# A change to a kernel

A Trainium2 kernel in raw Bass. Each change is traced through the code before it is run; then its result is given, and at the end why.

## The inputs

From the reference program:

~~~python
kernel_name = 'mk_seq_postln_d2_jaxref_r4_2f2ebc'
~~~

The reference program's inputs, by name, type and shape:

~~~text
L0_attn_x: float32 [8, 512, 256]
L0_attn_past_kv: float32 [16, 16, 16]
L0_attn_W_qkv: float32 [256, 768]
L0_attn_gn_weight: float32 [16]
L0_attn_gn_bias: float32 [16]
L0_ffn_W_fc: float32 [1024, 256]
L0_ffn_ln_w: float32 [1024]
L0_ffn_ln_b: float32 [1024]
L0_ffn_W_proj: float32 [256, 1024]
L1_attn_Wq: float32 [256, 256]
L1_attn_Wk: float32 [256, 256]
L1_attn_Wv: float32 [256, 256]
L1_attn_lambda_params: float32 [4]
L1_attn_g1: float32 [256]
L1_attn_g2: float32 [16]
L1_attn_g3: float32 [256]
L1_attn_W1: float32 [256, 256]
L1_attn_W2: float32 [256, 256]
L1_ffn_w_router: float32 [256, 8]
L1_ffn_wi: float32 [8, 256, 1024]
L1_ffn_wo: float32 [8, 1024, 256]
~~~

## The kernel

This version passes the check below. Parts that the changes do not touch are left out, as marked.

~~~python
from contextlib import ExitStack
import numpy as np
import concourse.bass as bass
from concourse import mybir
F32 = mybir.dt.float32
F32R = mybir.dt.float32r
BF16 = mybir.dt.bfloat16
I32 = mybir.dt.int32
U32 = mybir.dt.uint32
ALU = mybir.AluOpType
ACT = mybir.ActivationFunctionType
AX = mybir.AxisListType
P = 128
BATCH, SEQ, DIM = 8, 512, 256
TOKENS = BATCH * SEQ
TILES = TOKENS // P
TPB = SEQ // P
KD = DIM // P
HEADS, HD = 16, 16
HPK = P // HD
HID = 1024
NH = HID // P
LN_EPS = 1e-5
# ... lines 24 to 29 left out
GROUPS = UNIT // P
HALF = 64
RING = 3
RUN = 4
ROWS4 = DIM // RUN
EXPERTS, CAP, TOPK, MGROUPS = 8, 160, 2, 2
TPG = TILES // MGROUPS
# ... lines 37 to 43 stand in the diff
    gamma = 1.0 - 2.0 ** (-5.0 - np.arange(HEADS, dtype=np.float64))
    p = np.arange(P)
    parts = {}
# ... lines 47 to 61 left out
    parts["first"] = np.tile(EXPERTS - np.arange(EXPERTS), (P, 1))
    parts["firsthalf"] = (p % HD < HD // 2).astype(np.float64)[:, None]
    parts["sums"] = np.stack([(p // 32 % 2 == k) / (32.0 * HID) for k in range(2)], 1)
    parts["rmseps"] = np.full((P, 1), RMS_EPS)
# ... lines 66 to 72 stand in the diff
    at, where = 0, {}
    for name, a in parts.items():
        where[name] = (at, a.shape[1])
        at += a.shape[1]
    return np.concatenate([a for a in parts.values()], 1).astype(np.float32), where
LAYER0_CONSTS = ("block", "decay", "qdecay", "kdecay", "tiledecay", "even", "odd")
# ... lines 79 to 81 left out
class Signal:
    def __init__(self, net, ctx, name, head=0):
        self.sem = ctx.enter_context(net.nc.semaphore(name))
        self.head = head
        net.signals.append(self.sem)
        if head:
            net.nc.sync.sem_inc(self.sem, head)
    def after(self, count):
        return count + self.head
class Steps:
    def __init__(self, sem):
        self.sem, self.base, self.k = sem, 0, 0
    def done(self, more=0):
        self.k += more
        return self.base + self.k
    def enter(self, i, per):
        self.entry, self.per = self.base + self.k, per
        self.base, self.k = self.entry + i * per, 0
    def leave(self, times):
        assert self.k == self.per, (self.k, self.per)
        self.base, self.k = self.entry + times * self.per, 0
class Net:
    def __init__(self, nc, ctx, args):
        self.nc, self.args, self.ctx = nc, args, ctx
        self.sb = lambda name, shape, dt=F32: ctx.enter_context(nc.sbuf_tensor(name, shape, dt))
        self.passed = ctx.enter_context(nc.semaphore("passed"))
        self.passed_act = ctx.enter_context(nc.semaphore("passed_act"))
        self.passed_pool = ctx.enter_context(nc.semaphore("passed_pool"))
        self.x_res = self.sb("x_res", [P, TILES, DIM])
        self.w1T = self.sb("w1T", [P, KD, DIM])
        self.w2T = self.sb("w2T", [P, KD, DIM])
# ... lines 113 to 122 stand in the diff
        for name, (at, n) in WHERE.items():
# ... lines 124 to 140 left out
        self.signals = []
        self.par_in, self.g_in, self.wr_in = (Signal(self, ctx, n) for n in ("par_in", "g_in", "wr_in"))
        self.signals = []
# ... lines 144 to 146 left out
def retention(net, ctx):
    nc, a = net.nc, net.args
    def sb(name, shape, dt=F32):
        return ctx.enter_context(nc.sbuf_tensor("r_" + name, shape, dt))
# ... lines 151 to 157 stand in the diff
    rT, yT, square = sb("rT", [P, KD, SEQ]), sb("yT", [P, KD, SEQ]), sb("square", [P, P])
    xin = [sb(f"xin{i}", [P, DIM]) for i in range(4)]
    two = range(2)
# ... lines 161 to 191 left out
    xT_ready = sig("xT_ready")
# ... lines 193 to 217 left out
    rstd_ready = sig("rstd_ready")
# ... lines 219 to 225 stand in the diff
        with sp.Fori(0, BATCH) as b:
            for t in range(TPB):
                sp.wait_ge(x_turned.sem, x_turned.after(b * TPB + (t + 1 - 4)))
                sp.wait_ge(x_kept.sem, x_kept.after(b * TPB + (t + 1 - 4)))
                sp.dma_start(xin[t][:, :], x_rows[bass.ds(b * TPB + t, 1), :, :].rearrange("a p d -> (a p) d"))\
                    .then_inc(x_in[t].sem, 16)
    @block.gpsimd
    def _(pool):
# ... lines 234 to 250 left out
        steps = Steps(pool_step.sem)
# ... lines 252 to 469 left out
        steps = Steps(dve_step.sem)
# ... lines 471 to 516 left out
        scale, shift, tmp = (gaff[:, j, :] for j in range(3))
# ... lines 518 to 539 left out
        def add_rows(b, t):
            i = b * TPB + t
            dve.wait_ge(back_made.sem, back_made.after(i + 1))
            dve.wait_ge(x_kept.sem, x_kept.after(i + 1))
            dve.tensor_tensor(y1[t][:, :], pB[t % 2], flat(i), ALU.add).then_inc(back_taken.sem, 1)
            dve.wait_ge(back_taken.sem, back_taken.after(i + 1))
            dve.bn_stats(bst[:, t, :], y1[t][:, :]).then_inc(steps.sem, 1)
            dve.wait_ge(steps.sem, steps.done(1))
            dve.sem_inc(net.passed, 1)
            dve.bn_aggr(mv[:, t, :], bst[:, t, :]).then_inc(mv_ready.sem, 1)
        def norm_rows(b, t):
            i = b * TPB + t
            dve.wait_ge(rstd_ready.sem, rstd_ready.after(i + 1))
            dve.tensor_scalar(flat(i), y1[t][:, :], mv[:, t, 0:1], rstd[:, t:t + 1], ALU.subtract, ALU.mult)
# ... lines 554 to 585 left out
def rstd_of(pool, steps, out, var, eps, net, scale=1.0):
    pool.sem_inc(net.passed_pool, 1)
    pool.tensor_scalar(out, var, scale, eps, ALU.mult, ALU.add).then_inc(steps.sem, 1)
    pool.wait_ge(steps.sem, steps.done(1))
    return pool.tensor_tensor(out, out, net.table["minushalf"][:, 0:out.shape[1]], ALU.pow)
def batches(eng, body, steps=None, per=0):
# ... lines 592 to 602 left out
class Phase:
    def __init__(self, net, ctx, prefix):
        self.net, self.ctx, self.prefix = net, ctx, prefix
    def sb(self, name, shape, dt=F32):
        return self.ctx.enter_context(self.net.nc.sbuf_tensor(f"{self.prefix}_{name}", shape, dt))
# ... lines 608 to 614 stand in the diff
    raw_fc = ph.sb("raw_fc", [P, NH, DIM])
    raw_pj = ph.sb("raw_pj", [P, KD, HID])
# ... lines 617 to 628 left out
    sums, total, quant, turned, taken, step = (ph.sig(n) for n in ("sums", "total", "quant", "turned", "taken", "step"))
# ... lines 630 to 632 left out
        banks.append(([(sq[n], m, k) for k in range(KD) for m in range(KD)], dst))
# ... lines 634 to 647 left out
    block = ctx.enter_context(nc.Block())
# ... lines 649 to 666 left out
        for dst, src in ((net.gnw, "L0_attn_gn_weight"), (net.gnb, "L0_attn_gn_bias")):
# ... lines 668 to 679 left out
    def _(act):
        for n in range(SQUARES):
            dst = banks[n][1]
            act.wait_ge(turned.sem, turned.after(n + 1))
            nc.scalar.activation(dst, shaped(bank_of(n), dst), ACT.Copy).then_inc(taken_act.sem, 1)
    @block.vector
    def _(dve):
        steps = Steps(step.sem)
# ... lines 688 to 701 left out
        for j, raw in enumerate((raw_fc, raw_pj)):
# ... lines 703 to 727 left out
        for n, (blocks, _) in enumerate(banks):
# ... lines 729 to 746 left out
def ternary_ffn(net, ctx):
    nc = net.nc
    ph = Phase(net, ctx, "f")
    two, four = range(2), range(4)
# ... lines 751 to 754 left out
# ... lines 755 to 761 stand in the diff
    pS = ph.ps("pS", [P, SEQ])
    pB = pS[:, 0:TPB * 2].rearrange("p (t s) -> p t s", s=2)
    turned, xh_ready, xl_ready = (ph.sig(n) for n in ("turned", "xh_ready", "xl_ready"))
    up_made, gelued, high, split, squared = ph.sig("up_made"), ph.sig("gelued", 2), ph.sig("high"), ph.sig("split", NH), ph.sig("squared")
    down_made, y_taken = ph.sig("down_made", 4), ph.sig("y_taken", 2 * TPB)
    summed, sums_kept, sums_made, sums_taken = ph.sig("summed", 2), ph.sig("sums_kept"), ph.sig("sums_made"), ph.sig("sums_taken")
# ... lines 768 to 783 stand in the diff
# ... lines 784 to 786 left out
            mm.then_inc(turned.sem, 1)
# ... lines 788 to 876 left out
    def _(pool):
        steps = Steps(pool_step.sem)
        def inner(b):
            pool.wait_ge(var_ready.sem, var_ready.after(b + 1))
            rstd_of(pool, steps, rs[:, :], var[:, :], LN_EPS, net).then_inc(rs_ready.sem, 1)
        def outer(b):
            pool.wait_ge(rows_ready.sem, rows_ready.after(b + 1))
            rstd_of(pool, steps, yrs[:, :], ymv[:, :, 1], LN_EPS, net).then_inc(yrs_ready.sem, 1)
            pool.wait_ge(yrs_ready.sem, yrs_ready.after(b + 1))
            mean_square = net.q_rs[:, b * TPB:(b + 1) * TPB]
            pool.tensor_tensor(mean_square, yrs[:, :], yrs[:, :], ALU.mult).then_inc(steps.sem, 1)
            pool.wait_ge(steps.sem, steps.done(1))
            pool.tensor_tensor(mean_square, mean_square, ymv[:, :, 1], ALU.mult).then_inc(steps.sem, 1)
            pool.wait_ge(steps.sem, steps.done(1))
            rstd_of(pool, steps, mean_square, mean_square, RMS_EPS, net).then_inc(q_rs_ready.sem, 1)
        for b in range(BATCH):
            inner(b)
            outer(b)
# ... lines 895 to 901 stand in the diff
        def low_part(b, c):
            n = NH * b + c
            dve.wait_ge(high.sem, high.after(n + 1))
# ... lines 905 to 941 left out
        def norm(b):
            dve.wait_ge(yrs_ready.sem, yrs_ready.after(b + 1))
            for t in range(TPB):
                ins = dve.tensor_scalar(net.x_res[:, b * TPB + t, :], y[:, t, :], ymv[:, t, 0:1], yrs[:, t:t + 1], ALU.subtract, ALU.mult)
            ins.then_inc(steps.sem, 1)
            dve.wait_ge(steps.sem, steps.done(1))
# ... lines 948 to 968 left out
def attention_inputs(net, ctx):
    nc, a = net.nc, net.args
    ph = Phase(net, ctx, "q")
    two = range(2)
    held = lambda name, shape, dt=F32: net.projections.enter_context(nc.sbuf_tensor(name, shape, dt))
    net.ring = [held(f"t_ring{i}", [P, GROUPS * HEADS // RUN, HALF * RUN]) for i in range(RING)]
    net.q = [held(f"t_q{i}", [P, HEADS, HALF]) for i in two]
    own, net.signals = net.signals, []
    net.ring_zeroed = Signal(net, net.projections, "ring_zeroed")
    net.ring_in = [Signal(net, net.projections, f"ring_in{i}") for i in range(RING)]
    net.q_in = [Signal(net, net.projections, f"q_in{i}") for i in two]
    net.signals = own
# ... lines 981 to 992 left out
    pE = [ph.ps(f"pE{i}", [P, SEQ]) for i in range(4)]
    pV = [ph.ps(f"pV{i}", [P, SEQ]) for i in two]
    lam_ready, exp_lam = (ph.sig(n) for n in ("lam_ready", "exp_lam"))
    xn_ready, turned, xT_ready = (ph.sig(n, 1) for n in ("xn_ready", "turned", "xT_ready"))
    e_made, e_taken, v_made = ph.sig("e_made"), ph.sig("e_taken", 4), ph.sig("v_made")
    item_ready = ph.sig("item_ready", 6)
    stored = [ph.sig(f"stored{n}", 16) for n in range(3)]
# ... lines 1000 to 1006 stand in the diff
        for b in range(BATCH):
            for n in range(3):
                sp.wait_ge(item_ready.sem, item_ready.after(ITEMS * b + KD * (n + 1)))
                if n == 0:
                    sp.dma_start(net.q_dram[:, b * SEQ:(b + 1) * SEQ].rearrange("(k p) t -> p k t", p=P), res_q).then_inc(stored[n].sem, 16)
# ... lines 1012 to 1087 left out
        steps = Steps(step.sem)
# ... lines 1089 to 1091 left out
        def norm(b, p):
            if not isinstance(b, int) or b >= 2:
                dve.wait_ge(turned.sem, turned.after(b - 1))
                dve.sem_inc(net.passed, 1)
            for t in range(TPB):
                ins = dve.tensor_scalar(xn[p][:, t, :], tile_of(net, b * TPB + t), net.q_rs[:, bass.ds(b * TPB + t, 1)], None, ALU.mult)
            ins.then_inc(xn_ready.sem, 1)
# ... lines 1099 to 1137 left out
        first = (m // 2 * GROUPS + j) * P + m % 2 * HALF
        src = net.q_dram.rearrange("(h e) t -> e h t", e=HD)[:, :, first:first + HALF]
        sp.dma_start(net.q[m % 2][j * HD:(j + 1) * HD, :, :], src).then_inc(net.q_in[m % 2].sem, 16)
def load_diagonal(net, sp, part, m, i):
    runs = HEADS // RUN
    for j in range(GROUPS):
        first = ((m // 2 * GROUPS + j) * P + m % 2 * HALF) * RUN
        src = net.kv_dram[part].rearrange("(a p) t -> p a t", p=HD)[:, :, first:first + HALF * RUN]
# ... lines 1146 to 1150 left out
def per_token_attention(net, ctx):
    nc, a = net.nc, net.args
    ph = Phase(net, ctx, "t")
    two = range(2)
# ... lines 1155 to 1171 left out
        ph.sig(n, 4) for n in ("a_made", "a_taken", "t_made", "t_taken", "o_made", "o_taken", "u_made", "u_taken"))
    w_made, w_squared, w_scaled, summed = (ph.sig(n, 2) for n in ("w_made", "w_squared", "w_scaled", "summed"))
# ... lines 1174 to 1180 stand in the diff
        for m in range(1, CHUNKS):
            if m >= 2:
                sp.wait_ge(a_made.sem, a_made.after(SETS * (m - 1)))
                load_queries(net, sp, m)
                sp.wait_ge(o_made.sem, o_made.after(SETS * (m - 1)))
                load_keys(net, sp, m)
            sp.wait_ge(a_made.sem, a_made.after(SETS * m))
            load_values(net, sp, m)
    @block.tensor
    def _(pe):
# ... lines 1191 to 1295 left out
        steps = Steps(step.sem)
# ... lines 1297 to 1372 left out
def attention_mlp_and_route(net, ctx):
    nc, a = net.nc, net.args
    ph = Phase(net, ctx, "m")
    net.wi = [net.sb(f"wi{i}", [P, KD, HID]) for i in range(2)]
    net.wo = [net.sb(f"wo{i}", [P, NH, DIM]) for i in range(2)]
    own, net.signals = net.signals, []
# ... lines 1379 to 1384 stand in the diff
    ac = ph.sb("ac", [P, TPB, DIM])
# ... lines 1386 to 1390 left out
    yst, ymv, yrs = ph.sb("yst", [P, TPB, 6]), ph.sb("ymv", [P, TPB, 2]), ph.sb("yrs", [P, TPB])
# ... lines 1392 to 1397 left out
    copied, turned, aT_ready = (ph.sig(n) for n in ("copied", "turned", "aT_ready"))
    h_made, gelued, y_made, y_taken = ph.sig("h_made"), ph.sig("gelued"), ph.sig("y_made", 2), ph.sig("y_taken", 2)
    s_ready, mv_ready, yrs_ready, xn_ready = (ph.sig(n) for n in ("s_ready", "mv_ready", "yrs_ready", "xn_ready"))
    z_turned, xT_ready, l_made, l_taken = ph.sig("z_turned", 2), ph.sig("xT_ready", 1), ph.sig("l_made", 1), ph.sig("l_taken", 1)
    step, pool_step = ph.sig("step"), ph.sig("pool_step")
    lg = net.lg
    pr, s8, tmp = ph.sb("pr", [P, TILES, EXPERTS]), ph.sb("s8", [P, TILES, EXPERTS]), ph.sb("tmp", [P, TILES, EXPERTS])
    m1 = ph.sb("m1", [P, TILES])
# ... lines 1406 to 1413 stand in the diff
    slots, sources = (route[:, at - KEPT:at - KEPT + n] for at, n in (WHERE["slots"], WHERE["sources"]))
# ... lines 1415 to 1420 stand in the diff
        body(0, False, True)
        with eng.Fori(1, GB) as b:
# ... lines 1423 to 1425 left out
            if steps:
# ... lines 1427 to 1444 stand in the diff
        def base(b):
            pool.wait_ge(y_taken.sem, y_taken.after(2 * b))
            pool.sem_inc(net.passed_pool, 1)
# ... lines 1448 to 1465 left out
    def _(pe):
# ... lines 1467 to 1509 left out
        def count(g, kept):
            pe.wait_ge(mask_ready.sem, mask_ready.after(g + 1))
            pe.wait_ge(l_taken.sem, l_taken.after(kept))
            chosen = mask[:, g, :, :, :].rearrange("p k t e -> p (k t) e")
            pe.matmul(pC, tri[:, :], chosen.rearrange("p n e -> p (n e)"), start=True, stop=False, skip_group_check=True)
            for n in range(PAIRS - 1):
                behind = PAIRS - 1 - n
# ... lines 1517 to 1519 left out
        def ids(g):
            if g == 0:
                pe.wait_ge(xT_ready.sem, xT_ready.after(2 * BATCH))
            pe.wait_ge(given_ready.sem, given_ready.after(g + 1))
            for n in range(PAIRS):
# ... lines 1525 to 1532 stand in the diff
                turn_x(b - 1, 0)
            if behind:
# ... lines 1535 to 1554 left out
    def _(act):
# ... lines 1556 to 1594 left out
        all_batches(act, body)
# ... lines 1596 to 1601 stand in the diff
        def rows(b):
# ... lines 1603 to 1616 left out
        def norm(b):
            dve.wait_ge(yrs_ready.sem, yrs_ready.after(b + 1))
            dve.wait_ge(z_turned.sem, z_turned.after(2 * b))
            for t in range(TPB):
                ins = dve.tensor_scalar(xn[:, t, :], y[:, t, :], ymv[:, t, 0:1], yrs[:, t:t + 1], ALU.subtract, ALU.mult)
            ins.then_inc(xn_ready.sem, 1)
            for t in range(TPB):
                ins = dve.tensor_scalar(tile_of(net, b * TPB + t), y[:, t, :], ymv[:, t, 0:1], yrs[:, t:t + 1], ALU.subtract, ALU.mult)
            ins.then_inc(x_kept.sem, 1)
            dve.wait_ge(x_kept.sem, x_kept.after(b + 1))
# ... lines 1627 to 1629 left out
        def choose(g):
# ... lines 1631 to 1646 left out
            for k in range(TOPK):
# ... lines 1648 to 1658 left out
                if k < TOPK - 1:
                    dve.scalar_tensor_tensor(out=prg, in0=chosen, scalar=-2.0, in1=prg, op0=ALU.mult, op1=ALU.add).then_inc(steps.sem, 1)
                    dve.wait_ge(steps.sem, steps.done(1))
            dve.sem_inc(mask_ready.sem, 1)
        def give(g):
# ... lines 1664 to 1670 stand in the diff
                .then_inc(p_taken.sem, 1)
            dve.wait_ge(p_taken.sem, p_taken.after(g + 1))
# ... lines 1673 to 1694 stand in the diff
            dve.wait_ge(steps.sem, steps.done(1))
            dve.tensor_copy(net.y_id[:, g, :], idf[:, 1, 0, :])
            dve.tensor_copy(net.y_id[mine, 2, :], idf[mine, 1, 1, :]).then_inc(steps.sem, 1)
# ... lines 1698 to 1707 left out
        for src, dst in ((net.table["tri"], tri), (net.table["ones"], ones)):
# ... lines 1709 to 1717 left out
# ... lines 1718 to 1723 stand in the diff
    sp.dma_start(net.wo[p][:, :, :], a["L1_ffn_wo"][bass.ds(e, 1), :, :].rearrange("a (k p) n -> p (a k) n", p=P)).then_inc(net.w_in[p].sem, 16)
def fetch_rows(net, pool, e, r):
    n = RTILES[r][1]
# ... lines 1727 to 1739 stand in the diff
    yo = [ph.sb(f"yo{i}", [P, 3, DIM]) for i in two]
# ... lines 1741 to 1750 stand in the diff
    def in_pairs(eng, body, steps=None, per=0):
        with eng.Fori(0, EXPERTS // 2 - 1) as i:
# ... lines 1753 to 1756 left out
            if steps:
# ... lines 1758 to 1770 stand in the diff
            if r == 1:
                pool.wait_ge(d_dve.sem, d_dve.after(e + 1))
# ... lines 1773 to 1793 stand in the diff
# ... lines 1794 to 1796 left out
            for k in range(KD):
                for r, (r0, n) in enumerate(RTILES):
# ... lines 1799 to 1805 stand in the diff
                    pe.wait_ge(h_split.sem, h_split.after(NH * e + c - 3))
                terms = [(w, x, k) for w, x in ((wih, xh), (wih, xl), (wil, xh)) for k in range(KD)]
                for j, (w, x, k) in enumerate(terms):
                    mm = pe.matmul(pH[c % 4][:, :], w[:, k, c * P:(c + 1) * P], x[p][:, k, :], start=(j == 0), stop=(j == len(terms) - 1))
# ... lines 1810 to 1816 stand in the diff
                    pe.wait_ge(d_act.sem, d_act.after(2 * e + 1))
                elif later(e, 1):
                    if r == 0:
                        pe.wait_ge(d_act.sem, d_act.after(2 * e))
                    else:
                        pe.wait_ge(d_dve.sem, d_dve.after(e))
                terms = [(h, w, c) for h, w in ((hh, woh), (hh, wol), (hl, woh)) for c in range(NH)]
                for j, (h, w, c) in enumerate(terms):
# ... lines 1825 to 1830 stand in the diff
        def wi_part(e, p):
            act.wait_ge(w_in[p].sem, w_in[p].after(16 * (e - p) + 32))
            if later(e, 1):
                act.wait_ge(h_made.sem, h_made.after(NH * e))
            nc.scalar.activation(wih[:, :, :], wi[p][:, :, :], ACT.Copy).then_inc(wi_high.sem, 1)
        def wo_part(e, p):
            if later(e, 1):
                act.wait_ge(d_made.sem, d_made.after(3 * e))
            nc.scalar.activation(woh[:, :, :], wo[p][:, :, :], ACT.Copy).then_inc(wo_high.sem, 1)
        def body(e, p, behind):
            if later(e, 1):
                act.wait_ge(d_made.sem, d_made.after(3 * e))
            for c in range(NH):
                act.wait_ge(h_made.sem, h_made.after(NH * e + c + 1))
# ... lines 1845 to 1867 stand in the diff
            for k in range(KD):
                ins = dve.tensor_copy(xh[p][:, k, :], pX[k][:, :])
            ins.then_inc(step.sem, 1)
            dve.wait_ge(step.sem, step.after(e + 1))
# ... lines 1872 to 1874 left out
        def body(e, p, behind):
            for c in range(NH):
                dve.wait_ge(h_high.sem, h_high.after(NH * e + c + 1))
                dve.scalar_tensor_tensor(out=hl[:, c, :], in0=pH[c % 4][:, :], scalar=0.0, in1=hh[:, c, :],
                                         op0=ALU.max, op1=ALU.subtract).then_inc(h_split.sem, 1)
                if c == 3 and later(e, 1):
                    wo_part(e, p)
# ... lines 1882 to 1981 stand in the diff
            with ExitStack() as ctx:
                done = ctx.enter_context(nc.semaphore("shown"))
                block = ctx.enter_context(nc.Block())
                src = net.att_res if shown == "att" else net.x_res
                @block.sync
                def _(sp):
                    sp.dma_start(out.rearrange("b (t p) d -> p (b t) d", p=P), src[:, :, :]).then_inc(done, 16)
                    sp.wait_ge(done, 16)
# ... lines 1990 to 2003 left out
~~~

## The check

Each version is built for the chip and then run in the instruction-level simulator with its race detector on. The run must end, and the outputs must be finite and agree with the reference within bounds. A version can fail by a data race, a semaphore race, a deadlock, NaN or inf, wrong values, a read of memory that it has not written, or a refusal by the build. The simulator fills memory that was never written with NaN and refuses most reads of bytes that still belong to an earlier tile.

## Change 1, to the kernel above

~~~diff
--- before.py
+++ after.py
@@ -37,7 +37,8 @@
 ROWS = MGROUPS * CAP
 SLOTS = EXPERTS * ROWS
 RTILES = [(0, 128), (128, 128), (256, 64)]
-NOWHERE = TOPK * TOKENS
+NOWHERE = TOKENS
+WORDS = 6
 SPARE = CAP - P
 PAIRS = TOPK * TPG
 def constant_table(names, of_them):
@@ -66,7 +67,7 @@
     parts["minushalf"] = np.full((P, HEADS), -0.5)
     parts["slots"] = np.tile(np.arange(CAP) + 1, (P, 1))
     group, k, t = np.meshgrid(np.arange(MGROUPS), np.arange(TOPK), np.arange(TPG), indexing="ij")
-    of_tile = np.stack([0 * t, (group * TPG + t) * P, k * TOKENS - NOWHERE], -1)
+    of_tile = np.stack([0 * t, (group * TPG + t) * P, 0 * t - NOWHERE], -1)
     of_row = np.array([1, 0, 0])
     parts["sources"] = of_tile.reshape(1, -1) + p[:, None] * np.tile(of_row, TOPK * MGROUPS * TPG)[None, :]
     parts = {name: a for name, a in parts.items() if (name in names) == of_them}
@@ -113,10 +114,11 @@
         self.q_dram = nc.dram_tensor("q_dram", [DIM, TOKENS], F32).ap()
         self.kv_dram = nc.dram_tensor("kv_dram", [2, ROWS4, TOKENS * RUN], F32).ap()
         self.x_dram = nc.dram_tensor("x_dram", [TOKENS, DIM], F32).ap()
-        self.y_dram = nc.dram_tensor("y_dram", [TOPK * TOKENS, DIM], F32).ap()
+        self.sum_dram = nc.dram_tensor("sum_dram", [TOKENS, DIM], F32).ap()
         self.att_res = self.sb("att_res", [P, TILES, DIM])
         self.lg = self.sb("lg", [P, TILES, EXPERTS])
         self.gates = self.sb("gates", [P, TOPK, TILES])
+        self.slot_gate = self.sb("slot_gate", [P, 3, EXPERTS])
         self.x_id, self.y_id = self.sb("x_id", [P, 3, EXPERTS], U32), self.sb("y_id", [P, 3, EXPERTS], U32)
         self.const = self.sb("const", [P, KEPT])
         self.table = {}
@@ -151,7 +153,7 @@
     def ps(name, shape):
         return ctx.enter_context(nc.psum_tensor("r_" + name, shape, F32))
     def sig(name, head=0):
-        return Signal(net, ctx, "r_" + name, head)
+        return Signal(net, net.short, "r_" + name, head)
     w, pkv_raw, w_in = net.w, net.pkv_raw, net.w0_in
     pkv = sb("pkv", [P, KD, P])
     gnw, gnb, gn_in = net.gnw, net.gnb, net.gn_in
@@ -219,7 +221,6 @@
     pool_step = sig("pool_step")
     dve_step = sig("dve_step")
     x_rows = a["L0_attn_x"].rearrange("b (t p) d -> (b t) p d", p=P)
-    nc.all_engine_barrier()
     block = ctx.enter_context(nc.Block())
     @block.sync
     def _(sp):
@@ -608,7 +609,7 @@
     def ps(self, name, shape):
         return self.ctx.enter_context(self.net.nc.psum_tensor(f"{self.prefix}_{name}", shape, F32))
     def sig(self, name, head=0):
-        return Signal(self.net, self.ctx, f"{self.prefix}_{name}", head)
+        return Signal(self.net, self.net.short, f"{self.prefix}_{name}", head)
 def prepare(net, ctx):
     nc, a = net.nc, net.args
     ph = Phase(net, ctx, "w")
@@ -755,7 +756,6 @@
     y, xb = ph.sb("y", [P, TPB, DIM]), ph.sb("xb", [P, TPB, DIM])
     both, var, rs, shift = ph.sb("both", [P, TPB, 2]), ph.sb("var", [P, TPB]), ph.sb("rs", [P, TPB]), ph.sb("shift", [P, TPB])
     yst, ymv, yrs = ph.sb("yst", [P, TPB, 6]), ph.sb("ymv", [P, TPB, 2]), ph.sb("yrs", [P, TPB])
-    zero_row, zero_ready, zeroed = ph.sb("zero_row", [P, DIM]), ph.sig("zero_ready"), ph.sig("zeroed")
     pX = ph.ps("pX", [P, SEQ])
     pH = [ph.ps(f"pH{i}", [P, SEQ]) for i in two]
     pY = [[ph.ps(f"pY{i}{h}", [P, 2, DIM]) for h in two] for i in two]
@@ -768,16 +768,7 @@
     var_ready, rs_ready, rows_ready, yrs_ready = (ph.sig(n) for n in ("var_ready", "rs_ready", "rows_ready", "yrs_ready"))
     q_rs_ready = ph.sig("q_rs_ready", 1)
     step, pool_step = ph.sig("step"), ph.sig("pool_step")
-    nc.all_engine_barrier()
     block = ctx.enter_context(nc.Block())
-    @block.sync
-    def _(sp):
-        sp.wait_ge(zero_ready.sem, zero_ready.after(1))
-        y_rows = net.y_dram.rearrange("(q a p) d -> q p a d", p=P, q=4)
-        for q in range(4):
-            sp.dma_start(y_rows[q], zero_row[:, :].rearrange("p (a d) -> p a d", a=1).broadcast_to([P, TOPK * TILES // 4, DIM]))\
-                .then_inc(zeroed.sem, 16)
-        sp.wait_ge(zeroed.sem, zeroed.after(64))
     @block.tensor
     def _(pe):
         def turn(b, k):
@@ -895,7 +886,6 @@
     @block.vector
     def _(dve):
         steps = Steps(step.sem)
-        dve.memset(zero_row[:, :], 0.0).then_inc(zero_ready.sem, 1)
         def low(b, k):
             dve.wait_ge(xh_ready.sem, xh_ready.after(2 * b + k + 1))
             dve.tensor_tensor(xl[b % 2][:, k, :], pX[:, :], xh[b % 2][:, k, :], ALU.subtract).then_inc(xl_ready.sem, 1)
@@ -1000,7 +990,6 @@
     step, nothing_ready = ph.sig("step"), ph.sig("nothing_ready")
     nothing = ph.sb("nothing", [P, 1])
     ITEMS = 3 * KD
-    nc.all_engine_barrier()
     block = ctx.enter_context(nc.Block())
     @block.sync
     def _(sp):
@@ -1174,7 +1163,6 @@
     root_ready, scaled, es_ready, er_ready, done = (ph.sig(n) for n in ("root_ready", "scaled", "es_ready", "er_ready", "done"))
     row_squared, step = ph.sig("row_squared"), ph.sig("step")
     att = net.att_res
-    nc.all_engine_barrier()
     block = ctx.enter_context(nc.Block())
     @block.sync
     def _(sp):
@@ -1379,6 +1367,9 @@
     net.w_in = [Signal(net, net.ctx, f"w_in{i}") for i in range(2)]
     net.xr = [net.sb(f"xr{i}", [P, 3, DIM]) for i in range(2)]
     net.x_in = [Signal(net, net.ctx, f"x_in{i}") for i in range(2)]
+    net.wih, net.wil = (net.sb(n, [P, KD, HID], F32R) for n in ("wih", "wil"))
+    net.woh, net.wol = (net.sb(n, [P, NH, DIM], F32R) for n in ("woh", "wol"))
+    net.w_split = Signal(net, net.ctx, "w_split")
     net.signals = own
     two = range(2)
     wr = net.wr
@@ -1406,8 +1397,9 @@
     big = [P, MGROUPS, TOPK, TPG, EXPERTS]
     mask, pos = ph.sb("mask", big, BF16), ph.sb("pos", [P, PAIRS, EXPERTS])
     posk = ph.sb("posk", [P, MGROUPS, PAIRS])
-    hot = [ph.sb(f"hot{g}", [P, PAIRS, CAP], BF16) for g in two]
-    given = ph.sb("given", [P, MGROUPS, PAIRS, 3, EXPERTS], BF16)
+    hot = ph.sb("hot", [P, PAIRS, CAP], BF16)
+    given = ph.sb("given", [P, MGROUPS, PAIRS, WORDS, EXPERTS], BF16)
+    gate_parts, gate_rest = ph.sb("gate_parts", [P, 3, PAIRS], BF16), ph.sb("gate_rest", [P, PAIRS])
     tri, ones = ph.sb("tri", [P, P], BF16), ph.sb("ones", [P, P], BF16)
     idf = ph.sb("idf", [P, 2, 2, EXPERTS])
     route, route_in = ph.sb("route", [P, CONSTS.shape[1] - KEPT]), ph.sig("route_in")
@@ -1415,6 +1407,7 @@
     pI = [pZ, pX[:, 0, :]]
     shifted, exped, mask_ready, p_made, p_taken = (ph.sig(n) for n in ("shifted", "exped", "mask_ready", "p_made", "p_taken"))
     given_ready, hot_ready, ids_made, x_id_ready = (ph.sig(n) for n in ("given_ready", "hot_ready", "ids_made", "x_id_ready"))
+    w_high, sum_out = ph.sig("w_high"), ph.sig("sum_out")
     x_kept, x_out, tables_ready = ph.sig("x_kept"), ph.sig("x_out"), ph.sig("tables_ready")
     GB = BATCH // MGROUPS
     def all_batches(eng, body, steps=None, per=0):
@@ -1427,18 +1420,19 @@
                 steps.leave(GB - 1)
         for b in range(GB, BATCH):
             body(b, True, b < BATCH - 1)
-    nc.all_engine_barrier()
-    block = ctx.enter_context(nc.Block())
+    block = ctx.enter_context(nc.Block(no_gpsimd_drain=True))
     @block.sync
     def _(sp):
         for e in range(2):
             load_expert(net, sp, e, e)
         sp.dma_start(route[:, :], a["consts"][:, KEPT:]).then_inc(route_in.sem, 16)
-        x_rows = net.x_dram.rearrange("(b t p) d -> b p t d", p=P, t=TPB)
+        x_rows, sum_rows = (d.rearrange("(b t p) d -> b p t d", p=P, t=TPB) for d in (net.x_dram, net.sum_dram))
         for b in range(BATCH):
             sp.wait_ge(x_kept.sem, x_kept.after(b + 1))
             sp.dma_start(x_rows[b], net.x_res[:, b * TPB:(b + 1) * TPB, :]).then_inc(x_out.sem, 16)
+            sp.dma_start(sum_rows[b], net.x_res[:, b * TPB:(b + 1) * TPB, :]).then_inc(sum_out.sem, 16)
         sp.wait_ge(x_out.sem, x_out.after(16 * BATCH))
+        sp.wait_ge(sum_out.sem, sum_out.after(16 * BATCH))
     @block.gpsimd
     def _(pool):
         steps = Steps(pool_step.sem)
@@ -1525,8 +1519,8 @@
                 if n % 8 == 0:
                     pe.wait_ge(hot_ready.sem, hot_ready.after(4 * g + n // 8 + 1))
                 what = given[:, g, n, :, :].rearrange("p v e -> p (v e)")
-                pe.matmul(pI[g][:, 0:24], hot[g][:, n, 0:P], what, start=(n == 0), stop=(n == PAIRS - 1), skip_group_check=True)
-                mm = pe.matmul(pI[g][:, 24:48], hot[g][:, n, SPARE:CAP], what, start=False, stop=(n == PAIRS - 1), skip_group_check=True)
+                pe.matmul(pI[g][:, 0:WORDS * EXPERTS], hot[:, n, 0:P], what, start=(n == 0), stop=(n == PAIRS - 1), skip_group_check=True)
+                mm = pe.matmul(pI[g][:, WORDS * EXPERTS:2 * WORDS * EXPERTS], hot[:, n, SPARE:CAP], what, start=False, stop=(n == PAIRS - 1), skip_group_check=True)
             mm.then_inc(ids_made.sem, 1)
         def body(b, before, behind):
             if before:
@@ -1596,6 +1590,9 @@
         take_x(BATCH - 1, 0)
         take_x(BATCH - 1, 1)
         exp(1)
+        act.wait_ge(net.w_in[0].sem, net.w_in[0].after(32))
+        nc.scalar.activation(net.wih[:, :, :], net.wi[0][:, :, :], ACT.Copy).then_inc(w_high.sem, 1)
+        nc.scalar.activation(net.woh[:, :, :], net.wo[0][:, :, :], ACT.Copy).then_inc(w_high.sem, 1)
     @block.vector
     def _(dve):
         steps = Steps(step.sem)
@@ -1664,7 +1661,21 @@
             chosen = mask[:, g, :, :, :].rearrange("p k t (a e) -> p (k t) a e", a=1).broadcast_to([P, PAIRS, 3, EXPERTS])
             what = sources[:, g * PAIRS * 3:(g + 1) * PAIRS * 3].rearrange("p (n v a) -> p n v a", v=3, a=1)
             dve.wait_ge(mask_ready.sem, mask_ready.after(g + 1))
-            dve.tensor_tensor(given[:, g, :, :, :], chosen, what.broadcast_to([P, PAIRS, 3, EXPERTS]), ALU.mult).then_inc(given_ready.sem, 1)
+            dve.tensor_tensor(given[:, g, :, 0:3, :], chosen, what.broadcast_to([P, PAIRS, 3, EXPERTS]), ALU.mult)
+            gate = net.gates[:, :, g * TPG:(g + 1) * TPG]
+            rest = gate_rest[:, :].rearrange("p (k t) -> p k t", k=TOPK)
+            parts = [gate_parts[:, i, :].rearrange("p (k t) -> p k t", k=TOPK) for i in range(3)]
+            dve.tensor_copy(parts[0], gate).then_inc(steps.sem, 1)
+            dve.wait_ge(steps.sem, steps.done(1))
+            dve.tensor_tensor(rest, gate, parts[0], ALU.subtract).then_inc(steps.sem, 1)
+            dve.wait_ge(steps.sem, steps.done(1))
+            dve.tensor_copy(parts[1], rest).then_inc(steps.sem, 1)
+            dve.wait_ge(steps.sem, steps.done(1))
+            dve.tensor_tensor(parts[2], rest, parts[1], ALU.subtract).then_inc(steps.sem, 1)
+            dve.wait_ge(steps.sem, steps.done(1))
+            each = gate_parts[:, :, :].rearrange("p v (n a) -> p n v a", a=1).broadcast_to([P, PAIRS, 3, EXPERTS])
+            dve.tensor_tensor(given[:, g, :, 3:6, :], chosen, each, ALU.mult).then_inc(given_ready.sem, 1)
+            dve.wait_ge(given_ready.sem, given_ready.after(g + 1))
         def place(g):
             dve.wait_ge(p_made.sem, p_made.after(g + 1))
             dve.tensor_tensor(pos[:, :, :].rearrange("p n e -> p (n e)"), pC, mask[:, g, :, :, :].rearrange("p k t e -> p (k t e)"), ALU.mult)\
@@ -1673,22 +1684,27 @@
             dve.tensor_reduce(posk[:, g, :], pos[:, :, :], AX.X, ALU.add).then_inc(steps.sem, 1)
             dve.wait_ge(steps.sem, steps.done(1))
         def one_hot(g):
+            if g:
+                dve.wait_ge(ids_made.sem, ids_made.after(g))
             numbers = slots.rearrange("p (a c) -> p a c", a=1).broadcast_to([P, 8, CAP])
             for q in range(4):
                 places = posk[:, g, 8 * q:8 * q + 8].rearrange("p (n a) -> p n a", a=1).broadcast_to([P, 8, CAP])
-                dve.tensor_tensor(hot[g][:, 8 * q:8 * q + 8, :], numbers, places, ALU.is_equal).then_inc(hot_ready.sem, 1)
+                dve.tensor_tensor(hot[:, 8 * q:8 * q + 8, :], numbers, places, ALU.is_equal).then_inc(hot_ready.sem, 1)
         def keep_ids(g):
             dve.wait_ge(ids_made.sem, ids_made.after(g + 1))
             last = slice(P - SPARE, P)
             mine = slice(g * SPARE, (g + 1) * SPARE)
-            each = [(pI[g][:, 24 * i:24 * i + 24].rearrange("p (v e) -> p e v", v=3), i) for i in two]
+            words = WORDS * EXPERTS
+            each = [(pI[g][:, words * i:words * (i + 1)].rearrange("p (v e) -> p e v", v=WORDS), i) for i in two]
             dve.tensor_reduce(idf[:, 0, 0, :], each[0][0][:, :, 0:2], AX.X, ALU.add)
             dve.tensor_reduce(idf[mine, 0, 1, :], each[1][0][last, :, 0:2], AX.X, ALU.add).then_inc(steps.sem, 1)
             dve.wait_ge(steps.sem, steps.done(1))
             dve.tensor_copy(net.x_id[:, g, :], idf[:, 0, 0, :])
             dve.tensor_copy(net.x_id[mine, 2, :], idf[mine, 0, 1, :]).then_inc(x_id_ready.sem, 1)
-            dve.tensor_reduce(idf[:, 1, 0, :], each[0][0], AX.X, ALU.add)
-            dve.tensor_reduce(idf[mine, 1, 1, :], each[1][0][last, :, :], AX.X, ALU.add).then_inc(steps.sem, 1)
+            dve.tensor_reduce(idf[:, 1, 0, :], each[0][0][:, :, 0:3], AX.X, ALU.add)
+            dve.tensor_reduce(idf[mine, 1, 1, :], each[1][0][last, :, 0:3], AX.X, ALU.add).then_inc(steps.sem, 1)
+            dve.tensor_reduce(net.slot_gate[:, g, :], each[0][0][:, :, 3:6], AX.X, ALU.add)
+            dve.tensor_reduce(net.slot_gate[mine, 2, :], each[1][0][last, :, 3:6], AX.X, ALU.add)
             dve.wait_ge(steps.sem, steps.done(1))
             dve.tensor_scalar(idf[:, 1, 0, :], idf[:, 1, 0, :], float(NOWHERE), None, ALU.add)
             dve.tensor_scalar(idf[mine, 1, 1, :], idf[mine, 1, 1, :], float(NOWHERE), None, ALU.add).then_inc(steps.sem, 1)
@@ -1718,6 +1734,9 @@
         place(1)
         one_hot(1)
         keep_ids(1)
+        for n, (low, raw, high) in enumerate(((net.wil, net.wi[0], net.wih), (net.wol, net.wo[0], net.woh))):
+            dve.wait_ge(w_high.sem, w_high.after(n + 1))
+            dve.tensor_tensor(low[:, :, :], raw[:, :, :], high[:, :, :], ALU.subtract).then_inc(net.w_split.sem, 1)
 def load_expert(net, sp, e, p):
     a = net.args
     sp.dma_start(net.wi[p][:, :, :], a["L1_ffn_wi"][bass.ds(e, 1), :, :].rearrange("a (k p) n -> p (a k) n", p=P)).then_inc(net.w_in[p].sem, 16)
@@ -1727,13 +1746,12 @@
     pool.indirect_dma_start(net.xr[e % 2][0:n, r, :], None, net.x_dram[:, :],
                             bass.IndirectOffsetOnAxis(ap=net.x_id[0:n, r, e:e + 1], axis=0),
                             bounds_check=TOKENS - 1, oob_is_err=False).then_inc(net.x_in[e % 2].sem, 16)
-def experts(net, ctx):
+def experts_and_sum(net, ctx):
     nc = net.nc
     ph = Phase(net, ctx, "e")
     two = range(2)
     wi, wo, w_in = net.wi, net.wo, net.w_in
-    wih, wil = (ph.sb(n, [P, KD, HID], F32R) for n in ("wih", "wil"))
-    woh, wol = (ph.sb(n, [P, NH, DIM], F32R) for n in ("woh", "wol"))
+    wih, wil, woh, wol = net.wih, net.wil, net.woh, net.wol
     xr, x_in = net.xr, net.x_in
     xh, xl = ([ph.sb(f"{n}{i}", [P, KD, ROWS], F32R) for i in two] for n in ("xh", "xl"))
     hh, hl = (ph.sb(n, [P, NH, ROWS], F32R) for n in ("hh", "hl"))
@@ -1741,10 +1759,19 @@
     pX = [ph.ps(f"pX{k}", [P, ROWS]) for k in range(KD)]
     pH = [ph.ps(f"pH{i}", [P, ROWS]) for i in range(4)]
     pD = [ph.ps(f"pD{i}", [P, DIM]) for i in two]
+    stats, mean_var, root = ph.sb("stats", [P, TILES, 6]), ph.sb("mean_var", [P, TILES, 2]), ph.sb("root", [P, TILES])
+    sum_in = [ph.sig(f"sum_in{b}") for b in range(BATCH)]
+    mean_var_ready, root_ready, normed, out_stored, pool_step, dve_step = (
+        ph.sig(n) for n in ("mean_var_ready", "root_ready", "normed", "out_stored", "pool_step", "dve_step"))
+    sum_rows = net.sum_dram.rearrange("(b t p) d -> b p t d", p=P, t=TPB)
+    out_rows = net.out.rearrange("b (t p) d -> b p t d", p=P)
+    def of(b):
+        return slice(b * TPB, (b + 1) * TPB)
     stored, yo_free = [ph.sig(f"stored{i}") for i in two], ph.sig("yo_free", 2)
     turned, x_split, h_made, h_high, h_split, d_made, d_act, d_dve = (
         ph.sig(n, 3) for n in ("turned", "x_split", "h_made", "h_high", "h_split", "d_made", "d_act", "d_dve"))
-    wi_high, wi_split, wo_high, wo_split, step = (ph.sig(n) for n in ("wi_high", "wi_split", "wo_high", "wo_split", "step"))
+    wi_high, wi_split, wo_high, wo_split = (ph.sig(n, 1) for n in ("wi_high", "wi_split", "wo_high", "wo_split"))
+    step = ph.sig("step")
     DTILES = RTILES
     def later(i, n):
         return not isinstance(i, int) or i >= n
@@ -1758,13 +1785,20 @@
                 steps.leave(EXPERTS // 2 - 1)
         body(EXPERTS - 2, 0, True)
         body(EXPERTS - 1, 1, False)
-    nc.all_engine_barrier()
     block = ctx.enter_context(nc.Block())
     @block.sync
     def _(sp):
         for e in range(2, EXPERTS):
             sp.wait_ge(d_made.sem, d_made.after(3 * (e - 1)))
             load_expert(net, sp, e, e % 2)
+        for p in two:
+            sp.wait_ge(stored[p].sem, stored[p].after(48 * EXPERTS // 2))
+        for b in range(BATCH):
+            sp.dma_start(net.x_res[:, of(b), :], sum_rows[b]).then_inc(sum_in[b].sem, 16)
+        for b in range(BATCH):
+            sp.wait_ge(normed.sem, normed.after(b + 1))
+            sp.dma_start(out_rows[b], net.att_res[:, of(b), :]).then_inc(out_stored.sem, 16)
+        sp.wait_ge(out_stored.sem, out_stored.after(16 * BATCH))
     @block.gpsimd
     def _(pool):
         def send_rows(e, r):
@@ -1773,21 +1807,24 @@
             else:
                 pool.wait_ge(d_act.sem, d_act.after(2 * e + 1 + r // 2))
             n = RTILES[r][1]
-            pool.indirect_dma_start(net.y_dram[:, :], bass.IndirectOffsetOnAxis(ap=net.y_id[0:n, r, e:e + 1], axis=0),
-                                    yo[e % 2][0:n, r, :], None, bounds_check=TOPK * TOKENS - 1, oob_is_err=False)\
+            pool.indirect_dma_start(net.sum_dram[:, :], bass.IndirectOffsetOnAxis(ap=net.y_id[0:n, r, e:e + 1], axis=0),
+                                    yo[e % 2][0:n, r, :], None, bounds_check=TOKENS - 1, oob_is_err=False,
+                                    compute_op=ALU.add)\
                 .then_inc(stored[e % 2].sem, 16)
         for e in range(EXPERTS):
             if e + 2 < EXPERTS:
                 pool.wait_ge(turned.sem, turned.after(e + 1))
                 for r in range(3):
                     fetch_rows(net, pool, e + 2, r)
-            if e >= 2:
-                pool.wait_ge(stored[e % 2].sem, stored[e % 2].after(48 * (e // 2)))
+            if e:
+                pool.wait_ge(stored[1 - e % 2].sem, stored[1 - e % 2].after(48 * ((e + 1) // 2)))
                 pool.sem_inc(yo_free.sem, 1)
             for r in range(3):
                 send_rows(e, r)
-        for p in two:
-            pool.wait_ge(stored[p].sem, stored[p].after(48 * EXPERTS // 2))
+        steps = Steps(pool_step.sem)
+        for b in range(BATCH):
+            pool.wait_ge(mean_var_ready.sem, mean_var_ready.after(b + 1))
+            rstd_of(pool, steps, root[:, of(b)], mean_var[:, of(b), 1], LN_EPS, net).then_inc(root_ready.sem, 1)
     @block.tensor
     def _(pe):
         def front(e, p):
@@ -1799,7 +1836,7 @@
                     mm = pe.transpose(pX[k][:, r0:r0 + n], xr[p][0:n, r, k * P:(k + 1) * P], net.table["ident"][0:n, 0:n])
             mm.then_inc(turned.sem, 1)
         def body(e, p, behind):
-            pe.wait_ge(wi_split.sem, wi_split.after(e + 1))
+            pe.wait_ge(wi_split.sem, wi_split.after(e))
             pe.wait_ge(x_split.sem, x_split.after(e + 1))
             for c in range(NH):
                 if later(e, 1) or c >= 4:
@@ -1810,7 +1847,7 @@
                 mm.then_inc(h_made.sem, 1)
             if behind:
                 front(e + 1, 1 - p)
-            pe.wait_ge(wo_split.sem, wo_split.after(e + 1))
+            pe.wait_ge(wo_split.sem, wo_split.after(e))
             pe.wait_ge(h_split.sem, h_split.after(NH * (e + 1)))
             for r, (c0, n) in enumerate(DTILES):
                 if r == 2:
@@ -1825,6 +1862,7 @@
                     mm = pe.matmul(pD[r % 2][0:n, :], h[:, c, c0:c0 + n], w[:, c, :], start=(j == 0), stop=(j == len(terms) - 1))
                 mm.then_inc(d_made.sem, 1)
         front(0, 0)
+        pe.wait_ge(net.w_split.sem, net.w_split.after(2))
         in_pairs(pe, body)
     @block.scalar
     def _(act):
@@ -1845,23 +1883,21 @@
                 nc.scalar.activation(hh[:, c, :], pH[c % 4][:, :], ACT.Relu).then_inc(h_high.sem, 1)
             if behind:
                 wi_part(e + 1, 1 - p)
-            act.wait_ge(yo_free.sem, yo_free.after(e + 1 - 2))
+            act.wait_ge(yo_free.sem, yo_free.after(e - 1))
             for r in (0, 2):
                 n = DTILES[r][1]
                 act.wait_ge(d_made.sem, d_made.after(3 * e + r + 1))
-                nc.scalar.activation(yo[p][0:n, r, :], pD[0][0:n, :], ACT.Copy).then_inc(d_act.sem, 1)
+                nc.scalar.activation(yo[p][0:n, r, :], pD[0][0:n, :], ACT.Copy, scale=net.slot_gate[0:n, r, bass.ds(e, 1)]).then_inc(d_act.sem, 1)
             if behind:
                 wo_part(e + 1, 1 - p)
-        wi_part(0, 0)
-        wo_part(0, 0)
         in_pairs(act, body)
     @block.vector
     def _(dve):
         def wi_part(e, p):
-            dve.wait_ge(wi_high.sem, wi_high.after(e + 1))
+            dve.wait_ge(wi_high.sem, wi_high.after(e))
             dve.tensor_tensor(wil[:, :, :], wi[p][:, :, :], wih[:, :, :], ALU.subtract).then_inc(wi_split.sem, 1)
         def wo_part(e, p):
-            dve.wait_ge(wo_high.sem, wo_high.after(e + 1))
+            dve.wait_ge(wo_high.sem, wo_high.after(e))
             dve.tensor_tensor(wol[:, :, :], wo[p][:, :, :], woh[:, :, :], ALU.subtract).then_inc(wo_split.sem, 1)
         def front(e, p):
             dve.wait_ge(turned.sem, turned.after(e + 1))
@@ -1882,100 +1918,59 @@
             if behind:
                 front(e + 1, 1 - p)
                 wi_part(e + 1, 1 - p)
-            dve.wait_ge(yo_free.sem, yo_free.after(e + 1 - 2))
+            dve.wait_ge(yo_free.sem, yo_free.after(e - 1))
             dve.wait_ge(d_made.sem, d_made.after(3 * e + 2))
-            dve.tensor_copy(yo[p][:, 1, :], pD[1][:, :]).then_inc(d_dve.sem, 1)
-        wi_part(0, 0)
-        wo_part(0, 0)
+            dve.tensor_scalar(yo[p][:, 1, :], pD[1][:, :], net.slot_gate[:, 1, bass.ds(e, 1)], None, ALU.mult).then_inc(d_dve.sem, 1)
         front(0, 0)
         in_pairs(dve, body)
-def combine(net, ctx):
-    nc = net.nc
-    ph = Phase(net, ctx, "c")
-    AHEAD = 3
-    ya = [ph.sb(f"ya{i}", [P, TOPK, TPB, DIM]) for i in range(AHEAD)]
-    y, yo = ([ph.sb(f"{n}{i}", [P, TPB, DIM]) for i in range(2)] for n in ("y", "yo"))
-    yst, ymv, yrs = ([ph.sb(f"{n}{i}", [P, TPB, w]) for i in range(2)] for n, w in (("yst", 6), ("ymv", 2), ("yrs", 1)))
-    y_in = [ph.sig(f"y_in{i}") for i in range(AHEAD)]
-    stored = [ph.sig(f"stored{i}") for i in range(2)]
-    ya_used, ymv_ready, yrs_ready, normed, step, pool_step = (
-        ph.sig(n) for n in ("ya_used", "ymv_ready", "yrs_ready", "normed", "step", "pool_step"))
-    out_rows = net.out.rearrange("b (t p) d -> b p t d", p=P)
-    y_rows = net.y_dram.rearrange("(k b t p) d -> k b p t d", k=TOPK, b=BATCH, p=P)
-    nc.all_engine_barrier()
-    block = ctx.enter_context(nc.Block())
-    @block.gpsimd
-    def _(pool):
-        steps = Steps(pool_step.sem)
-        for b in range(BATCH):
-            pool.wait_ge(ymv_ready.sem, ymv_ready.after(b + 1))
-            rstd_of(pool, steps, yrs[b % 2][:, :, 0], ymv[b % 2][:, :, 1], LN_EPS, net).then_inc(yrs_ready.sem, 1)
-    @block.vector
-    def _(dve):
-        steps = Steps(step.sem)
-        def add_rows(b):
-            dve.wait_ge(y_in[b % AHEAD].sem, y_in[b % AHEAD].after(32 * (b // AHEAD + 1)))
-            if b >= 2:
-                dve.wait_ge(normed.sem, normed.after(b - 1))
-            for k in range(TOPK):
-                for t in range(TPB):
-                    i = b * TPB + t
-                    src = y[b % 2][:, t, :] if k else net.x_res[:, i, :]
-                    ins = dve.scalar_tensor_tensor(out=y[b % 2][:, t, :], in0=ya[b % AHEAD][:, k, t, :], scalar=net.gates[:, k, i:i + 1],
-                                                   in1=src, op0=ALU.mult, op1=ALU.add)
-                ins.then_inc(steps.sem, 1)
-                dve.wait_ge(steps.sem, steps.done(1))
-            dve.sem_inc(ya_used.sem, 1)
-            for t in range(TPB):
-                ins = dve.bn_stats(yst[b % 2][:, t, :], y[b % 2][:, t, :])
+        steps = Steps(dve_step.sem)
+        def measure(b):
+            dve.wait_ge(sum_in[b].sem, sum_in[b].after(16))
+            for t in range(b * TPB, (b + 1) * TPB):
+                ins = dve.bn_stats(stats[:, t, :], net.x_res[:, t, :])
             ins.then_inc(steps.sem, 1)
             dve.wait_ge(steps.sem, steps.done(1))
-            for t in range(TPB):
-                ins = dve.bn_aggr(ymv[b % 2][:, t, :], yst[b % 2][:, t, :])
-            ins.then_inc(ymv_ready.sem, 1)
-        def norm_rows(b):
-            dve.wait_ge(yrs_ready.sem, yrs_ready.after(b + 1))
-            if b >= 2:
-                dve.wait_ge(stored[b % 2].sem, stored[b % 2].after(16 * (b // 2)))
-            for t in range(TPB):
-                ins = dve.tensor_scalar(yo[b % 2][:, t, :], y[b % 2][:, t, :], ymv[b % 2][:, t, 0:1], yrs[b % 2][:, t, :], ALU.subtract, ALU.mult)
+            for t in range(b * TPB, (b + 1) * TPB):
+                ins = dve.bn_aggr(mean_var[:, t, :], stats[:, t, :])
+            ins.then_inc(mean_var_ready.sem, 1)
+        def norm(b):
+            dve.wait_ge(root_ready.sem, root_ready.after(b + 1))
+            for t in range(b * TPB, (b + 1) * TPB):
+                ins = dve.tensor_scalar(net.att_res[:, t, :], net.x_res[:, t, :], mean_var[:, t, 0:1], root[:, t:t + 1], ALU.subtract, ALU.mult)
             ins.then_inc(normed.sem, 1)
         for b in range(BATCH):
-            add_rows(b)
+            measure(b)
             if b:
-                norm_rows(b - 1)
-        norm_rows(BATCH - 1)
-    @block.sync
-    def _(sp):
-        def fetch(b):
-            for k in range(TOPK):
-                sp.dma_start(ya[b % AHEAD][:, k, :, :], y_rows[k, b]).then_inc(y_in[b % AHEAD].sem, 16)
-        for b in range(AHEAD):
-            fetch(b)
-        for b in range(BATCH):
-            if b + AHEAD < BATCH:
-                sp.wait_ge(ya_used.sem, ya_used.after(b + 1))
-                fetch(b + AHEAD)
-            sp.wait_ge(normed.sem, normed.after(b + 1))
-            sp.dma_start(out_rows[b], yo[b % 2][:, :, :]).then_inc(stored[b % 2].sem, 16)
-        for st in stored:
-            sp.wait_ge(st.sem, st.after(16 * BATCH // 2))
-PHASES = [prepare, retention, ternary_ffn, attention_inputs, per_token_attention, attention_mlp_and_route, experts, combine]
+                norm(b - 1)
+        norm(BATCH - 1)
+PHASES = [prepare, retention, ternary_ffn, attention_inputs, per_token_attention, attention_mlp_and_route, experts_and_sum]
 FINAL = True
+def neighbours(numbers):
+    runs = []
+    for n in sorted(numbers):
+        if runs and runs[-1][1] == n:
+            runs[-1][1] = n + 1
+        else:
+            runs.append([n, n + 1])
+    return runs
 def program(nc, args, out, phases=len(PHASES), shown=False):
     with ExitStack() as whole:
         net = Net(nc, whole, args)
         net.out = out
+        before = ExitStack()
         for phase in PHASES[:phases]:
-            net.signals = []
+            net.signals, net.short = [], ExitStack()
             with ExitStack() as ctx:
                 phase(net, ctx)
             if phase is ternary_ffn:
                 net.layer0.close()
             if phase is per_token_attention:
                 net.projections.close()
-            for sem in net.signals:
-                nc.sync.sem_clear(sem)
+            before.close()
+            before = net.short
+            for first, behind in neighbours(sem.num for sem in net.signals):
+                nc.sync.sem_clear(range(first, behind))
+        before.close()
         net.layer0.close()
         net.projections.close()
         if shown:
~~~

### Trace

**Step 1, the hunks in order.**
- Constants: `NOWHERE = TOKENS` (4096), `WORDS = 6`; the third word of `sources` becomes `-NOWHERE`.
- Net: `y_dram` becomes `sum_dram [TOKENS, DIM]`; `slot_gate [P, 3, EXPERTS]` is new.
- Phase semaphores move to `net.short`; every printed `all_engine_barrier` before a Block goes.
- ternary_ffn: `zero_row` and its sync block go.
- MLP: persistent `wih/wil/woh/wol`, `w_split`; a single `hot`; `given` of six words; gate split; `no_gpsimd_drain`; `sum_dram` filled from `x_res`; expert 0 weights split at the tail.
- Experts: heads of 1 on four weight semaphores; gated `yo`; accumulating scatter; new `yo_free` schedule; final norm merged in.
- `program`: delayed release of semaphores, range clears.

**Step 2, indices.** A filled slot sums row, tile base and -4096, then adds 4096, giving the token id. Tile bases reach 31*128 = 3968, rows reach 127, and -4096 is a power of two, so each is exact in BF16. An empty slot sums to 0 and becomes 4096, beyond `bounds_check=TOKENS - 1`, so it is dropped. `x_id` still sums words 0:2. Indices hold.

**Step 3, six words in PSUM.** Matmuls fill columns 0:48 and 48:96 of `pI[g]`, 384 bytes. At n=0 the first has `start=True` and the second `start=False` on disjoint columns. The Trainium skill's PSUM page says a first matmul clears the bits of its bank, so the second overwrites, then both accumulate. `keep_ids` slices `words * i` with `v=WORDS`; `0:2`, `0:3`, `3:6` match how `given` is filled.

**Step 4, the gate split.** `parts[0]` is the BF16 gate, `rest` the difference, `parts[1]` its BF16, `parts[2]` the remainder: three 8-bit pieces, with a `steps` wait between each pair. The multiply by a 0/1 mask is exact. The `given[..., 0:3]` write has no increment, but the 3:6 write behind it on the in-order VectorE queue carries `given_ready`. Does the next `give` overwrite `gate_parts` too early? `wait_ge(given_ready.sem, given_ready.after(g + 1))` closes that. Whether `net.gates` is complete by then rests on left-out lines of `choose`.

**Step 5, one `hot`.** `one_hot(1)` waits `ids_made >= 1`, raised by the last matmul of `ids(0)`. `ids(0)` needs `hot_ready` 1..4 and `given_ready` 1, both issued earlier. No cycle, and no overwrite under the PE.

**Step 6, `slot_gate` reads of PSUM.** The two extra reduces stand directly behind the old last read, with no VectorE signal issued between them. The next `tensor_scalar` increment is behind them. Consumers sit in the next Block.

**Step 7, expert 0 weights.** ACT waits `w_in[0] >= 32`, so both loads landed, then raises `w_high` 1 and 2; VectorE waits 1 and 2 and raises `w_split` to 2. `w_split` is in `net.ctx` and outside the cleared list, and PE waits for 2. In experts, for e=1: ACT raises `wi_high` to 2 (head 1), VectorE waits `after(1)` = 2 and raises `wi_split` to 2, PE waits `after(1)` = 2. PE at e=0 waits 1, the head. At e=7 the values are 8, head plus seven parts. `wo` runs the same at c == 3.

**Step 8, `yo_free` and the accumulates.** Value `after(e-1)` = e+1, as before. Pool e=1: waits `stored[0] >= 48`, raises to 3. e=2: `stored[1] >= 48`, raises to 4. e=6: `stored[1] >= 144`, raises to 8. ACT at e=2 wants 3, so expert 0's rows have left; at e=7 it wants 8, so experts 1, 3, 5 have left. Could pool hang? At e=6 it waits `turned` for the front of expert 6, made in PE body 5, and issues its increment before sending. No cycle.
The skill's DMA page warns that an accumulate beside another access of the same bytes loses writes. Expert e starts only after e-1's full 48, and each earlier parity was waited likewise. The three scatters of one expert overlap in time, but a token takes one slot in an expert, since its two choices differ, so rows are distinct; empty slots are dropped.

**Step 9, `sum_dram`.** Eight stores initialize it with the residual; sync waits `sum_out >= 128` before the Block ends. It is read after `stored[p] >= 192` for both p, four experts times 48. The zero fill served only `y_dram`, so its loss exposes nothing.

**Step 10, the final norm.** Each `sum_in[b]` gets one load and VectorE waits 16. `bn_stats` is waited before `bn_aggr`; pool waits `mean_var_ready`; VectorE waits `root_ready`; sync stores after `normed` and waits 128. `x_res` has no other reader here, and the stores from it were awaited earlier.

**Step 11, barriers and clears.** Sync clears phase N's semaphores after its Block. Can phase N+1 be using those numbers? No: `before = net.short` keeps them allocated until phase N+1 has ended, and that Block's end stands between the clear and reuse in N+2. Head increments now race ahead of nothing certain: PE can raise `turned` before sync adds 3. VectorE waits 4, which needs both, because PE cannot reach a second `front` before `wi_split >= 1`, met only by the head. For `yo_free`, pool's first increment lies downstream of ACT and VectorE waits for 1, again met only by the head. Heads in other phases follow the same pattern where printed; left-out waits cannot be traced. The numbers of the `projections` semaphores, freed uncleared by printed lines, likewise depend on unseen lines.

**Step 12, pool drain and ACT operands.** Crossing the Block end are gathers into `xr`, persistent and guarded by `x_in`. The scale `slot_gate[0:n, r, e]` is an [n, 1] per-partition SBUF operand, which the skill's ScalarE page allows; VectorE's [P, 1] scalar is F32. `yo` is written from PSUM to SBUF, legal.

**Step 13, space and semaphore count.** MLP gains 32768 bytes for the weights, 3072 for `given` and small tiles, less 10240 for `hot`; the total has left-out parts. Experts holds roughly 176 KiB at most of what is printed. Two phases of semaphores together look below the 256 on the core, of which some are reserved.

**Step 14, weighing.** No certain fault was found. The riskiest new access is the accumulating scatter, closed by `pool.wait_ge(stored[1 - e % 2].sem, ...)`. The remaining doubts are head increments without a barrier, the unseen write of `net.gates`, and MLP space. The forecast is a pass.

Verdict before the run: it passes the check (chance of passing: 76 in 100).

### Result

The version failed with a semaphore race.

~~~text
SemaphoreRace: DVE (I-4733) increments semaphore 188:q_xn_ready from 2 to 3 and is not ordered after PE (I-4545)'s wait for it >= 2, which can be met by SP (I-4262) (incremented it to 1) and also by this update: on hardware the wait may pass after either.
~~~

## Trying a fix

`xn_ready` has head 1. PE's wait for `q_xn_ready` >= 2 should count SP's head and VectorE's first increment. `norm(b)` waits on `turned` only from b = 2, so VectorE raises `xn_ready` twice unheld. With `nc.all_engine_barrier()` removed from `attention_inputs`, nothing places the head before those two increments: they alone can reach 2. The second, 2 to 3 in the message, is ordered neither after PE's wait nor after SP's head. A repair must order every head before the engines enter the Block. The barrier does so for all of this phase's heads, where a VectorE wait would cover one. `per_token_attention` and `attention_mlp_and_route` lost the same line and have heads whose ordering rests on unprinted waits. In `experts_and_sum`, PE's wait for `wi_split`'s head already gives the order.

~~~diff
--- before.py
+++ after.py
@@ -991,4 +991,5 @@
     nothing = ph.sb("nothing", [P, 1])
     ITEMS = 3 * KD
+    nc.all_engine_barrier()
     block = ctx.enter_context(nc.Block())
     @block.sync
@@ -1164,4 +1165,5 @@
     row_squared, step = ph.sig("row_squared"), ph.sig("step")
     att = net.att_res
+    nc.all_engine_barrier()
     block = ctx.enter_context(nc.Block())
     @block.sync
@@ -1421,4 +1423,5 @@
         for b in range(GB, BATCH):
             body(b, True, b < BATCH - 1)
+    nc.all_engine_barrier()
     block = ctx.enter_context(nc.Block(no_gpsimd_drain=True))
     @block.sync
~~~

Each restored barrier stands after SP's head increments, so every VectorE increment of `xn_ready` is ordered after the head that PE's wait counts. No count or tile changes, and all engines reach each barrier. The retention and FFN phases precede the failing one and likely raised nothing. The risk is a later fault not yet reached: the unseen gate writes, the accumulating scatter, or the merged final phase. A pass is the likelier outcome. Chance of passing: 77 in 100.

The patched version failed with a semaphore race.

~~~text
SemaphoreRace: PE (I-10465) waits for semaphore $144 e_wo_split >= 1, which can be met by SP (I-8940) (incremented it to 1) and also by DVE (I-10095) (incremented it to 2): on hardware the wait may pass after either.
~~~

### A second try, on top of the first

The first fault is gone; another that it hid now shows, and the first try's reading of `experts_and_sum` was incomplete. PE's wait for `e_wo_split` >= 1 is `wo_split.after(0)`, expert 0, counting SP's head. Inside `in_pairs` the expert number is likely a loop register, for which `later(e, 1)` is true. VectorE then runs `wo_part` at c == 3 of expert 0, on `wo_high`'s head alone, and raises `wo_split`: the message's 2. SP issues `wo_split`'s head last of those four, behind the heads of `wi_split` and `wo_high`, so neither wait orders it before VectorE's increment, which PE's wait does not precede either. Without the head, that increment alone reaches 1. The removed barrier had ordered heads; a repair needs that again, and one barrier covers every head here.

~~~diff
--- before.py
+++ after.py
@@ -1789,4 +1789,5 @@
         body(EXPERTS - 2, 0, True)
         body(EXPERTS - 1, 1, False)
+    nc.all_engine_barrier()
     block = ctx.enter_context(nc.Block())
     @block.sync
~~~

With the barrier, VectorE's expert 0 increment of `wo_split` is ordered after the head that PE's wait counts, so it is harmless. Its extra write of `wol` repeats the same values before `h_split` reaches the count that PE needs, so PE reads no torn weights. No count or space changes. Still untried are the accumulating scatters, the new `yo_free` schedule and the final norm; on the printed waits they hold. Chance of passing: 84 in 100.

The patched version passed the check.

The run confirms that ordering the heads ahead of these four Blocks ends both races; the patched version was not run on a chip. It adds more order than needed: four of the removed barriers are back. Those in `per_token_attention` and `attention_mlp_and_route` rest on unseen waits and were tested by no run alone. The passing run kept retention and `ternary_ffn` without a barrier. Try 1's "already gives the order" is false for `wo_split`. Its "must order every head" is stricter than the rule: only a head that another increment can stand in for needs the order, and a wait by the producer of that increment would also give it. Try 2's reading of expert 0 as a loop register rests on left-out lines of `in_pairs`.

## Why change 1 failed

The rule comes from the settled semaphore semantics: an increment that a wait did not count is safe when ordered after that wait, or after the increments that it counted. A head is one of the counted increments. Before the change, each `nc.all_engine_barrier()` put the heads ahead of everything in its Block.

The second fault falls under the same rule. The old code had no head on `wo_split` and called `wo_part(0, 0)` before `in_pairs`. VectorE made every increment itself, so a further one for expert 0 came after the counted one. The change replaced that first part by a head from SP, and with the barrier gone no printed line orders that head before VectorE's increment for expert 0.

By arithmetic from the code, a chip would not be harmed by the `xn_ready` pair (not run): any two of SP, `norm(0)` and `norm(1)` include `norm(0)`, since the VectorE queue is strict FIFO by the Trainium skill's PSUM page. A late head only delays PE. Nor would the `wo_split` pair harm it, by the printed waits (not run): PE has waited `w_split` for both of expert 0's parts, and `h_split` still holds it until VectorE's repeated write of `wol` is done.

The trace in hindsight. Step 11 went wrong. It worked out heads for `turned` and `yo_free` in the experts phase, then wrote "Heads in other phases follow the same pattern where printed". The printed `norm` of `attention_inputs` has no wait for b = 0 and 1, so its producer can run two increments ahead, against a first wait of 1 + 1. Step 14 kept barrierless heads as a doubt but never tested this one.

Step 7 took `wo` to run "the same at c == 3". It did not ask whether `later(e, 1)` holds for expert 0 when e is no Python int. `later` returns true for any such e, so inside the loop `wo_split` likely has an increment that `wi_split` has not, and "PE at e=0 waits 1, the head" does not carry over to it.

Step 8 erred too. Pool's `turned` wait sits under `if e + 2 < EXPERTS`, so e=6 has none. The last is at e=5, `after(6)` = 9, met by expert 5's front in PE body 4. Its conclusion of no cycle still stands.

To carry over. When a barrier between initial semaphore increments and a block is removed, check for each semaphore with a head whether its other producers can reach the value of one of the consumer's waits by their own increments alone, before that wait has passed and with nothing ordering them after the head; if so, that wait can be met with or without the head.
